# A change to a kernel

A Trainium2 kernel in raw Bass. Each change is traced through the code before it is run; then its result is given, and at the end why.

## The kernel

This version passes the check below. Parts that the changes do not touch are left out, as marked.

~~~python
import math
from contextlib import ExitStack
import concourse.bass as bass
from concourse import mybir
F32 = mybir.dt.float32
BF16 = mybir.dt.bfloat16
I32 = mybir.dt.int32
ALU = mybir.AluOpType
ACT = mybir.ActivationFunctionType
AX = mybir.AxisListType
P = 128
D = 128
HEADS = 8
# ... lines 14 to 19 left out
PS_BANKS = 8
BANK = 512
GROUP = BANK // P
def ceil_div(a, b):
    return -(-a // b)
# ... lines 25 to 29 left out
    def __init__(self, handle):
        self.handle, self.value = handle, 0
    def up(self):
        self.value += 1
        return self.handle
def build(nc, x_in, src_in, dst_in, attr_in, ew_in, dist_in, W0, b0, W1, b1, W2, b2,
          G1, c1, G2, c2, Wq, bq, Wk, bk, Wv, bv, Wo, bo, lam, Wl, bl, Wr, out):
    N = x_in.shape[0]
    E = src_in.shape[0]
    NB = ceil_div(N, P)
    NP = NB * P
    LAST = N - (NB - 1) * P
    NT = ceil_div(E, P)
    OVER = NT * P - E
    QUADS = 4
    NS = ceil_div(NT + NB - 1, QUADS * GROUP) * QUADS * GROUP
    SR = ceil_div(NS, P)
    SRW = SR * P
    QS = NS // QUADS
    WHOLE = (NT - 1) * P
    FIELDS = 5
    DST, BEFORE, AFTER, SRC, WEIGHT = range(FIELDS)
    groups = [(lo, min(NB, lo + GROUP)) for lo in range(0, NB, GROUP)]
    NGR = len(groups)
    ctx = ExitStack()
    with ctx:
        def sb(name, shape, dt=F32):
            return ctx.enter_context(nc.sbuf_tensor(name, shape, dt))
# ... lines 58 to 66 stand in the diff
        table = [nc.dram_tensor(f"table{i}", [NP, D], F32).ap() for i in range(2)]
        ident = sb("ident", [P, P])
        iota_f = sb("iota_f", [P, P])
        iota_b = sb("iota_b", [P, P], BF16)
        busy_rows = sb("busy_rows", [P, BANK], BF16)
        X = sb("X", [P, NB, D])
        QV = sb("QV", [P, NB, D])
        ACCW = 3 * 3 * HEADS
        SOFT = 3 * HEADS
        work = sb("work", [P, max(QUADS * NB * ACCW, 2 * NB * D)])
        AGG = work[:, 0:NB * D].rearrange("p (b d) -> p b d", b=NB)
        Y = work[:, NB * D:2 * NB * D].rearrange("p (b d) -> p b d", b=NB)
        soft_acc = work[:, 0:QUADS * NB * ACCW].rearrange("p (q b c) -> p q b c", q=QUADS, b=NB)
        rel_col = sb("rel_col", [P, SRW])
        end_col = sb("end_col", [P, SRW])
        ew_col = sb("ew_col", [P, SRW])
        src_col = sb("src_col", [P, SRW], I32)
# ... lines 84 to 91 stand in the diff
        dis = sb("dis", [P, NB])
        deg = sb("deg", [P, NB])
        inv_cnt = sb("inv_cnt", [P, NB])
        ln_mv = sb("ln_mv", [P, NB, 2])
        ln_rstd = sb("ln_rstd", [P, NB])
        ln_shift = sb("ln_shift", [P, NB])
        step_no = sb("step_no", [P, SR])
        part_no = sb("part_no", [P, 1])
# ... lines 100 to 105 stand in the diff
        SLOTS = 10
        HOTS = 4
        gath = sb("gath", [P, SLOTS, D])
        hot = sb("hot", [P, 2 * HOTS, P])
# ... lines 110 to 121 stand in the diff
        psum = ctx.enter_context(nc.psum_tensor("psum", [P, PS_BANKS, BANK], F32))
        first_last = pool[0:1, 0:2 * NT].bitcast(I32).rearrange("a (k t) -> a k t", k=2)
        DR = max(d for d in range(1, P + 1) if E % d == 0)
        DC = E // DR
# ... lines 126 to 138 left out
        plan_t = hot[0:PLAN * SR, 0, :].bitcast(I32)
        step_rows = work[:, 0:SR * FIELDS * P].bitcast(I32).rearrange("p (s f) -> p s f", s=SR)
        raw_field = step_rows.rearrange("p s (f e) -> p s f e", f=FIELDS)
        ew_f = step_rows.bitcast(F32).rearrange("p s (f e) -> p s f e", f=FIELDS)[:, :, WEIGHT, :]
# ... lines 143 to 152 stand in the diff
        parts = pool[:, 0:SRW * PARTS // 2].bitcast(BF16).rearrange("p (s k) -> p s k", k=PARTS)
        rest = pool[:, SRW * 2:SRW * 3]
# ... lines 155 to 164 left out
        for lo in range(0, NS, BY_VECTOR + BY_SCALAR):
# ... lines 166 to 169 left out
        DEG_HALVES = sum(len(b) > 0 for _, b in DEG_ROUNDS)
        tr = pool[:, 0:4 * BANK].rearrange("p (k n) -> p k n", k=4)
        stage = pool[:, 4 * BANK:8 * BANK].rearrange("p (k n) -> p k n", k=4)
        square = pool[:, 8 * BANK:9 * BANK]
# ... lines 174 to 180 stand in the diff
        def take(n, *shape):
            size = n * math.prod(shape)
# ... lines 183 to 202 left out
        ROUNDS = QS // GROUP
        NG = ROUNDS * QUADS
        B_ATTR, B_QS, B_QD, B_K, B_END, B_SUM = range(6)
        B_LOGIT = (6, 7)
        ON_VECTOR = 2
# ... lines 208 to 216 left out
        def bias_of(name, n):
            return spread(bias[:, BI[name], :].rearrange("p (a d) -> p a d", a=1), 1, n)
        def col_bc(col, lo, hi):
            return spread(col[:, lo:hi].rearrange("p (b a) -> p b a", a=1), 2, D)
# ... lines 221 to 228 left out
        lam_made = sem("lam_made")
        ends_loaded = sem("ends_loaded")
# ... lines 231 to 236 stand in the diff
        offsets_made = sem("offsets_made")
        offsets_turned = sem("offsets_turned")
        offsets_spread = sem("offsets_spread")
        plan_made = sem("plan_made")
        tile_idx_made = sem("tile_idx_made")
# ... lines 242 to 254 left out
        cols_made = sem("cols_made")
# ... lines 256 to 273 left out
        pass_sems = [sem(f"pass_{k}") for k in ("hot", "multiplied", "freed", "added")]
        class Norm:
            def __init__(self, nth):
                self.var, self.root, self.shift, self.normed = norm_sems
                self.before = nth * NGR
        class Dense:
            def __init__(self, nth):
# ... lines 281 to 304 stand in the diff
        runs_clear = sem("runs_clear")
        rel_here = [sem(f"rel_here{i}") for i in range(3)]
# ... lines 307 to 311 left out
        qsrc_turned = sem("qsrc_turned")
# ... lines 313 to 332 left out
        m_scaled = sem("m_scaled")
        num_scaled = sem("num_scaled")
# ... lines 335 to 341 stand in the diff
        out_stored = sem("out_stored")
        def group_steps(g):
            first = (g % QUADS) * QS + (g // QUADS) * GROUP
            return range(first, first + GROUP)
        def load_plan(kind, which, first, n, top, reason):
            return nc.values_load_multi_w_load_instructions(
                plan_reg[which:which + 1, first:first + n], engines=[kind], min_val=0, max_val=top,
                skip_runtime_bounds_check_because=reason)[1]
# ... lines 350 to 355 stand in the diff
                         allow_slow_non_contiguous=True).then_inc(ends_loaded, 16)
            sp.dma_start(first_last[:, 1, 0:NT - 1], flat_row[:, P - 1:WHOLE:P],
                         allow_slow_non_contiguous=True).then_inc(ends_loaded, 16)
            sp.dma_start(first_last[:, 1, NT - 1:NT], flat_row[:, E - 1:E]).then_inc(ends_loaded, 16)
            fields = edge_tiles.rearrange("t (f e) -> t f e", f=FIELDS)
            for field, flat in ((DST, dst_in), (SRC, src_in), (WEIGHT, ew_in.bitcast(I32))):
# ... lines 362 to 364 left out
                sp.dma_start(fields[NT - 1:NT, field, skip:P],
                             flat[E - P + skip:E].rearrange("(t e) -> t e", t=1)).then_inc(tiles_written, 16)
            before, after = fields[:, BEFORE, :], fields[:, AFTER, :]
            sp.dma_start(before[1:NT - 1, :], dst_in[P - 1:WHOLE - 1].rearrange("(t e) -> t e", e=P)).then_inc(tiles_written, 16)
            sp.dma_start(before[0:1, 1:P], dst_in[0:P - 1].rearrange("(t e) -> t e", t=1)).then_inc(tiles_written, 16)
            sp.dma_start(before[NT - 1:NT, :], dst_in[E - P - 1:E - 1].rearrange("(t e) -> t e", t=1)).then_inc(tiles_written, 16)
# ... lines 371 to 376 stand in the diff
            sp.dma_start(before[0:1, 0:1], minus_row[:, 0:1]).then_inc(tiles_written, 16)
            sp.dma_start(after[NT - 1:NT, P - 1:P], minus_row[:, 0:1]).then_inc(tiles_written, 16)
# ... lines 379 to 385 left out
            sp.dma_start(plan_reg[:, :], plan_rows[:, 0:NS]).then_inc(plan_loaded, 16)
            sp.wait_ge(masks_made, 1)
# ... lines 388 to 393 stand in the diff
            sp.dma_start(att_tiles[0:NT - 1, :], att_flat[0:WHOLE].rearrange("(t e) -> t e", e=P)).then_inc(att_tiled, 16)
            sp.dma_start(att_tiles[NT - 1:NT, :], att_flat[E - P:E].rearrange("(t e) -> t e", t=1)).then_inc(att_tiled, 16)
            sp.wait_ge(att_rows_here, 16 * SR)
            sp.dma_start(step_masks[2].rearrange("(s p) e -> p s e", p=P), att_rows).then_inc(att_masks_stored, 16)
            def store(dest, source, ready, before, which):
                for g, (lo, hi) in enumerate(groups):
                    sp.wait_ge(ready, before + g + 1)
                    sp.dma_start(dest[lo * P:hi * P, :].rearrange("(b p) d -> p b d", p=P),
                                 source[:, lo:hi, :]).then_inc(stored[which], 16)
# ... lines 403 to 410 stand in the diff
                whole = min(hi, NB - 1)
                if whole > lo:
# ... lines 413 to 457 left out
        def gpsimd(gp):
# ... lines 459 to 478 left out
            for i in range(SR):
                gp.indirect_dma_start(
                    out=step_rows[:, i, :], out_offset=None, in_=edge_tiles[:, :],
                    in_offset=bass.IndirectOffsetOnAxis(ap=tile_idx[:, i:i + 1], axis=0),
# ... lines 483 to 489 left out
            for i in range(SR):
                gp.indirect_dma_start(
                    out=att_rows[:, i, :], out_offset=None, in_=att_tiles[:, :],
                    in_offset=bass.IndirectOffsetOnAxis(ap=tile_idx[:, i:i + 1], axis=0),
                    bounds_check=NT - 1, oob_is_err=False).then_inc(att_rows_here, 16)
# ... lines 495 to 501 stand in the diff
            gp.wait_ge(norm_att.shift, norm_att.before + NGR)
            gp.memset(work[:, NB * D:], 0.0).then_inc(work_clear, 1)
            gp.wait_ge(q_dense.turned, q_dense.before + NGR)
            gp.wait_ge(norm_att.normed, norm_att.before + NGR)
# ... lines 506 to 511 stand in the diff
                    if n >= SLOTS:
                        gp.wait_ge(qsrc_turned, n - SLOTS + 1)
                    gp.indirect_dma_start(
                        out=q_src[:, n % SLOTS, :], out_offset=None, in_=table[0][:, :],
                        in_offset=bass.IndirectOffsetOnAxis(ap=src_col[:, s:s + 1], axis=0),
                        bounds_check=NP - 1, oob_is_err=False).then_inc(qsrc_here[n % SLOTS], 16)
            for q in range(QUADS):
                gp.wait_ge(m_scaled, q + 1)
                gp.tensor_tensor(soft_acc[:, q, :, 2 * SOFT:3 * SOFT], soft_acc[:, q, :, 2 * SOFT:3 * SOFT],
                                 soft_acc[:, q, :, 0:SOFT], ALU.mult).then_inc(num_scaled, 1)
            gathers(gp, 5, table[1], passes[4])
        def gathers(gp, which, source, steps):
# ... lines 524 to 536 stand in the diff
            for name in ("off", "dgap"):
                for lo in range(0, NT, BANK):
                    hi = min(NT, lo + BANK)
# ... lines 540 to 546 stand in the diff
            pe.wait_ge(masks_made, 1)
            for n, (arr, dest, lo, hi) in enumerate(COLS):
                if n >= 4:
                    pe.wait_ge(cols_made, n - 3)
                for i in range(lo, hi):
                    ins = pe.transpose(psum[:, n % 4, (i - lo) * P:(i - lo + 1) * P], arr[:, i, :], ident[:, :])
# ... lines 553 to 570 left out
            for n, (k, lo, hi) in enumerate(DEG_TURNS):
                if k > 0 and lo == 0:
                    pe.wait_ge(deg_t_made, n)
                    for i in range(SR):
                        ins = pe.matmul(psum[:, 2, 0:NB], deg_t[:, i, :], block_hot[:, i, :], start=(i == 0), stop=(i == SR - 1))
                    ins.then_inc(deg_summed, 1)
                for i in range(lo, hi):
                    ins = pe.transpose(psum[:, lo // GROUP, (i - lo) * P:(i - lo + 1) * P], deg_of[:, k, i * P:(i + 1) * P],
# ... lines 579 to 581 left out
            for i in range(SR):
                ins = pe.matmul(psum[:, 3, 0:NB], deg_t[:, i, :], block_hot[:, i, :], start=(i == 0), stop=(i == SR - 1))
            ins.then_inc(deg_summed, 1)
            pe.wait_ge(weights_loaded, WEIGHTS_LOADED)
            pe.wait_ge(dis_made, 1)
            for k, name in enumerate(["Wq", "Wk", "Wv", "Wo", "Wl", "Wr"]):
                if k >= 1:
# ... lines 589 to 611 stand in the diff
                given(g)
                for k, source in enumerate(sources):
                    if g >= 2:
                        pe.wait_ge(d.copied, d.before + (g - 2) * K + k + 1)
# ... lines 616 to 625 stand in the diff
                elif g == 0 and d.before:
                    pe.wait_ge(d.drained, d.before)
                for i in range(hi - lo):
                    for k, w in enumerate(names):
# ... lines 630 to 642 stand in the diff
                if g >= 1:
                    pe.wait_ge(attr_copied, g)
                for j in range(GROUP):
                    n = g * GROUP + j
# ... lines 647 to 689 left out
            def ends_sum(c):
# ... lines 691 to 697 left out
                for q in range(QUADS):
                    ins = pe.matmul(psum[:, B_SUM, q * ACCW:(q + 1) * ACCW].rearrange("p (k c) -> p k c", k=3),
# ... lines 700 to 706 left out
            for g in range(NG + 2 * QUADS + 2):
# ... lines 708 to 712 left out
                if g < NG:
                    logits(g)
                if 0 <= c < NG:
                    ends_sum(c)
# ... lines 717 to 723 stand in the diff
            for g in range(NGR):
                norm_root(act, norm_x, g)
            act.wait_ge(iota_b_made, 1)
            act.wait_ge(cols_made, len(COLS))
            for n, (_, by_scalar) in enumerate(DEG_ROUNDS):
# ... lines 729 to 733 left out
                for i, s in enumerate(by_scalar):
                    act.activation(hot_b[:, first + i, :], iota_b[:, :], ACT.Abs, scale=-1.0,
                                   bias=rel_col[:, s:s + 1]).then_inc(scalar_order.up(), 1)
# ... lines 737 to 739 left out
            for g in range(NGR):
                normalise(act, norm_x, AGG, g)
            act.wait_ge(deg_clamped, 1)
            act.activation(dis[:, :], dis[:, :], ACT.Sqrt).then_inc(deg_root, 1)
            for k, name in enumerate(["Wq", "Wk", "Wv", "Wo", "Wl", "Wr"]):
# ... lines 745 to 751 stand in the diff
                    normalise(act, norm_gin, AGG, g - 1)
            normalise(act, norm_gin, AGG, NGR - 1)
            dense_copies(act, gin_1, 1, ACT.Copy)
# ... lines 755 to 767 left out
            def again(g):
                lo, hi = groups[g]
                for b in range(lo, hi):
                    ins = act.activation(AGG[:, b, :], X[:, b, :], ACT.Relu, bias=ln_shift[:, b:b + 1], scale=ln_rstd[:, b:b + 1])
# ... lines 772 to 791 left out
        def normalise(act, norm, dest, g):
            lo, hi = groups[g]
            act.wait_ge(norm.shift, norm.before + g + 1)
# ... lines 795 to 801 stand in the diff
                for k in range(K):
                    act.wait_ge(d.turned, d.before + g * K + k + 1)
# ... lines 804 to 810 stand in the diff
                    copy(g + 1)
                if after:
                    after(g)
        def attention_scalar(act):
            def block_rows(g):
                blocks = load_blocks(mybir.EngineType.Activation, group_steps(g)[0], GROUP)
# ... lines 817 to 865 left out
            for g in range(NG + 2 * QUADS + 2):
# ... lines 867 to 875 left out
                part_round, part = divmod(g - 1, QUADS)
                if 1 <= part_round <= ROUNDS and part in (1, 2):
                    softmax_exp(part_round - 1, part)
        def vector(v):
            own = vector_order
            def settle():
                v.wait_ge(own.handle, own.value)
            v.wait_ge(iotas_made, 3)
            v.tensor_scalar(ident[:, :], iota_f[:, :], part_no[:, 0:1], None, ALU.is_equal).then_inc(ident_made, 1)
            v.tensor_copy(iota_b[:, :], iota_f[:, :]).then_inc(iota_b_made, 1)
# ... lines 886 to 891 stand in the diff
            v.wait_ge(weights_loaded, WEIGHTS_LOADED)
            v.tensor_scalar(lam_row, lam_row, lam_col[0:DR, 0:1], None, ALU.add).then_inc(lam_made, 1)
# ... lines 894 to 934 stand in the diff
                v.wait_ge(gin_2.drained, gin_2.before + g + 1)
                v.tensor_tensor(X[:, lo:hi, :], X[:, lo:hi, :], AGG[:, lo:hi, :], ALU.add).then_inc(own.up(), 1)
                norm_feed(v, norm_att, g)
            for g, (lo, hi) in enumerate(groups):
                v.wait_ge(q_dense.multiplied, q_dense.before + g + 1)
                v.tensor_tensor(QV[:, lo:hi, :], product_of(g), bias_of("bq", hi - lo), ALU.add).then_inc(q_dense.drained, 1)
            attention_vector(v)
            join_vector(v, own, settle)
            for g, (lo, hi) in enumerate(groups):
                v.wait_ge(v_dense.multiplied, v_dense.before + g + 1)
                v.tensor_tensor(QV[:, lo:hi, :], product_of(g), bias_of("bv", hi - lo), ALU.add).then_inc(v_dense.drained, 1)
                v.wait_ge(v_dense.drained, v_dense.before + g + 1)
                for b in range(lo, hi):
                    by_head = QV[:, b, :].rearrange("p (h d) -> p h d", h=HEADS)
                    ins = v.tensor_tensor(by_head, by_head,
                                          spread(score[:, b, :].rearrange("p (h a) -> p h a", a=1), 2, HEAD_DIM), ALU.mult)
                ins.then_inc(v_weighted, 1)
            for g, (lo, hi) in enumerate(groups):
# ... lines 953 to 955 left out
                v.tensor_tensor(st, product_of(g), bias_of("bo", n), ALU.add).then_inc(o_dense.drained, 1)
                v.wait_ge(o_dense.drained, o_dense.before + g + 1)
                v.scalar_tensor_tensor(st, st, SLOPE, st, ALU.mult, ALU.max).then_inc(own.up(), 1)
                settle()
                v.tensor_tensor(X[:, lo:hi, :], X[:, lo:hi, :], st, ALU.add).then_inc(own.up(), 1)
# ... lines 961 to 972 stand in the diff
                st = stage[:, g % 4, 0:n * P].rearrange("p (b d) -> p b d", b=n)
                v.wait_ge(square_root, g + 1)
                v.reciprocal(nrm[:, lo:hi], nrm[:, lo:hi]).then_inc(own.up(), 1)
                settle()
# ... lines 977 to 990 stand in the diff
                v.tensor_tensor(sq, st, st, ALU.mult).then_inc(own.up(), 1)
                settle()
                v.tensor_reduce(nrm[:, lo:hi], sq, AX.X, ALU.add).then_inc(own.up(), 1)
                settle()
# ... lines 995 to 1001 stand in the diff
        def plan_vector(v, own, settle):
# ... lines 1003 to 1030 left out
            for i in range(SR):
# ... lines 1032 to 1036 left out
                v.scalar_tensor_tensor(step_junk, off_all, step_no[:, i:i + 1], dgap_all, ALU.is_le, ALU.mult,
                                       accum_out=block_of[:, i:i + 1]).then_inc(own.up(), 1)
            settle()
            v.tensor_scalar(tile_of[:, :], tile_of[:, :], -1.0, None, ALU.add).then_inc(own.up(), 1)
# ... lines 1041 to 1046 stand in the diff
            v.wait_ge(plan_turned, 1)
            v.tensor_copy(plan_t[:, :], psum[0:PLAN * SR, 4, 0:P]).then_inc(plan_t_made, 1)
        def step_rows_vector(v, own, settle):
            v.wait_ge(step_rows_here, 16 * SR)
# ... lines 1051 to 1056 stand in the diff
            settle()
            v.tensor_scalar(rel, rel, -1.0, float(P), ALU.max, ALU.min).then_inc(own.up(), 1)
            settle()
            v.tensor_scalar(valid, rel, 0.0, None, ALU.is_ge).then_inc(own.up(), 1)
# ... lines 1061 to 1142 left out
        def norm_begin(v, norm, g):
            lo, hi = groups[g]
            for b in range(lo, hi):
                ins = v.bn_stats(ln_stat[:, b, :], X[:, b, :])
            ins.then_inc(vector_order.up(), 1)
            v.wait_ge(vector_order.handle, vector_order.value)
            for b in range(lo, hi):
                ins = v.bn_aggr(ln_mv[:, b, :], ln_stat[:, b, :])
# ... lines 1151 to 1160 left out
        def norm_feed(v, norm, g):
            v.wait_ge(vector_order.handle, vector_order.value)
            norm_begin(v, norm, g)
            if g >= 1:
# ... lines 1165 to 1189 stand in the diff
                if g >= 2:
                    v.wait_ge(qdst_expanded, GROUP * (g - 1))
                v.tensor_scalar(expand[:, g % 2, :], rel_all[:, g % 3, :].bitcast(BF16), part_no[:, 0:1], None,
                                ALU.is_equal).then_inc(expanded, 1)
# ... lines 1194 to 1206 left out
            def settle(value):
                v.wait_ge(own.handle, value)
# ... lines 1209 to 1342 left out
        args.append(nc.dram_tensor(name, a.shape, mybir.dt.from_np(a.dtype), kind="ExternalInput").ap())
    out = nc.dram_tensor("out", arrays["x"].shape, F32, kind="ExternalOutput").ap()
    build(nc, *args, out)
    result = run_bass_kernel_spmd(nc, [arrays], core_ids=[0])
    return result.results[0]["out"]
~~~

## The check

Each version is built for the chip and then run in the instruction-level simulator with its race detector on. The run must end, and the outputs must be finite and agree with the reference within bounds. A version can fail by a data race, a semaphore race, a deadlock, NaN or inf, wrong values, a read of memory that it has not written, or a refusal by the build. The simulator fills memory that was never written with NaN and refuses most reads of bytes that still belong to an earlier tile. The race detector takes semaphore waits and drains, with what follows from them, as order. Queue order serves between TensorE's matmuls and transposes, except in the row-tile case below; on another engine it does not order a compute instruction's write after an earlier compute instruction's read, whatever the distance. It also counts as data races, when nothing orders them, two engines on one PSUM bank and 32-partition quadrant, reads included; two matmuls from different row tiles of one tiling mode into one bank and quadrant; and two Pool instructions in which different Q7 cores both read or both write the same 16 partitions, the cores being counted from each operand's start partition. A wait on an engine's compute instruction covers its earlier compute instructions. Most reads of SBUF or PSUM bytes last written under another tensor's name are refused, padding included.

## Change 1, to the kernel above

~~~diff
--- before.py
+++ after.py
@@ -58,9 +58,12 @@
         def sem(name):
             return ctx.enter_context(nc.semaphore(name))
         edge_tiles = nc.dram_tensor("edge_tiles", [NT, FIELDS * P], I32).ap()
-        PLAN = 2
+        PLAN = 3
+        PS = NT + NB - 1
         plan_rows = nc.dram_tensor("plan_rows", [PLAN, SRW], I32).ap()
         rel_rows = nc.dram_tensor("rel_rows", [SRW, P], BF16).ap()
+        src_steps = nc.dram_tensor("src_steps", [P, SRW], I32).ap()
+        src_tiles = nc.dram_tensor("src_tiles", [P, SRW], I32).ap()
         att_flat = nc.dram_tensor("att_flat", [E], F32).ap()
         att_tiles = nc.dram_tensor("att_tiles", [NT, P], F32).ap()
         step_masks = nc.dram_tensor("step_masks", [3, SRW, P], F32).ap()
@@ -84,8 +87,9 @@
         plan_reg = sb("plan_reg", [PLAN, NS], I32)
         weights = sb("weights", [P, 11, P])
         WI = {n: i for i, n in enumerate(["W0", "W1", "W2", "G1", "G2", "Wq", "Wk", "Wv", "Wo", "Wl", "Wr"])}
-        bias = sb("bias", [P, 9, P])
-        BI = {n: i for i, n in enumerate(["b0", "b1", "b2", "c1", "c2", "bq", "bv", "bo", "bl"])}
+        bias = sb("bias", [P, 7, P])
+        BI = {n: i for i, n in enumerate(["b2", "c1", "c2", "bq", "bv", "bo", "bl"])}
+        gcn_bias = sb("gcn_bias", [P, 2])
         bk_col = sb("bk_col", [P, 1])
         lam_col = sb("lam_col", [P, 1])
         head_sum = sb("head_sum", [P, 3, 32])
@@ -100,6 +104,7 @@
         tile_of = sb("tile_of", [P, SR])
         block_of = sb("block_of", [P, SR])
         tile_idx = sb("tile_idx", [P, SR], I32)
+        tile_slot = sb("tile_slot", [P, SR], I32)
         plan_cols = sb("plan_cols", [P, PLAN, SR])
         base_of = sb("base_of", [P, SR])
         forced = sb("forced", [P, SR])
@@ -110,12 +115,13 @@
         ones_row = hot[0:1, 1, :]
         minus_row = hot[0:1, 2, :].bitcast(I32)
         BATCH = 4
-        FREE = 8
+        FREE = 4
         RING = 64
         HOT_RING = 16
         AHEAD = 6
         SUM_BANKS = PS_BANKS - 1
-        KEEP_BUSY = 3
+        KEEP_BUSY = 2
+        NBATCH = RING // BATCH
         ln_stat = hot[:, HOTS:, :].rearrange("p a b -> p (a b)")[:, 0:NB * 6].rearrange("p (b k) -> p b k", k=6)
         NX = 15880
         pool = sb("pool", [P, NX])
@@ -143,10 +149,13 @@
         def rows_f(k):
             return pool[:, k * SRW:(k + 1) * SRW].rearrange("p (s e) -> p s e", s=SR)
         rel, valid, start, endr, lmask, srcf, tmp = (rows_f(k) for k in range(7))
+        step_src = pool[:, 7 * SRW:8 * SRW].bitcast(I32)
+        tile_src = Y.rearrange("p b d -> p (b d)")[:, 0:SRW].rearrange("p (s e) -> p s e", s=SR)
+        tile_src_i = tile_src.bitcast(I32)
         att_rows = rows_f(8)
         rel_b = pool[:, 9 * SRW:9 * SRW + SRW // 2].bitcast(BF16).rearrange("p (s e) -> p s e", s=SR)
         COLS = [(arr, dest, lo, min(SR, lo + GROUP))
-                for arr, dest in ((rel, rel_col), (ew_f, ew_col), (srcf, src_col), (endr, end_col))
+                for arr, dest in ((rel, rel_col), (ew_f, ew_col), (tile_src, src_col), (endr, end_col), (srcf, step_src))
                 for lo in range(0, SR, GROUP)]
         PARTS = 4
         PER = BANK // PARTS
@@ -174,7 +183,7 @@
         nrm = ln_shift
         gath_ring = pool[:, 9 * BANK:9 * BANK + RING * D].rearrange("p (k d) -> p k d", k=RING)
         hot_ring = pool[:, 9 * BANK + RING * D:9 * BANK + (RING + HOT_RING) * D].rearrange("p (k d) -> p k d", k=HOT_RING)
-        assert 9 * BANK + (RING + HOT_RING) * D <= NX and NS % RING == 0 and RING % FREE == 0
+        assert 9 * BANK + (RING + HOT_RING) * D <= NX and RING >= NB + FREE and RING & (RING - 1) == 0
         q_src = gath
         SLOT2 = 8
         used = [0]
@@ -231,6 +240,11 @@
         tiles_written = sem("tiles_written")
         x_loaded = sem("x_loaded")
         weights_loaded = sem("weights_loaded")
+        src_clear = sem("src_clear")
+        src_loaded = sem("src_loaded")
+        src_kept = sem("src_kept")
+        src_steps_here = sem("src_steps_here")
+        src_tiles_here = sem("src_tiles_here")
         WEIGHTS_LOADED = 16 * (11 + 9 + 2)
         TILES_WRITTEN = 16 * (6 + 5 + 2 + (1 if OVER else 0))
         dist_loaded = sem("dist_loaded")
@@ -281,24 +295,35 @@
                 self.turned, self.copied, self.multiplied, self.drained = dense_sems
                 self.before = nth * NGR
         class Pass:
-            def __init__(self, nth):
+            def __init__(self, nth, tail_banks):
                 self.hot, self.multiplied, self.freed, self.added = pass_sems
-                self.before = nth * NS
+                self.nth, self.before, self.tail_banks = nth, nth * PS, tail_banks
             def product(self, s):
-                t = self.before + s
-                if t % FREE == FREE - 1:
-                    return self.freed, t // FREE + 1
-                return self.multiplied, t - t // FREE + 1
+                freed = self.nth * (PS // FREE) + (s + 1) // FREE
+                if s % FREE == FREE - 1:
+                    return self.freed, freed
+                return self.multiplied, self.before + s + 1 - freed
+            def slot_free(self, t):
+                steps = t + FREE - 1 - RING + NB - 1 + 1
+                return self.nth * (PS // FREE) + ceil_div(steps, FREE) if steps > 0 else 0
+            def bank(self, s):
+                return s % SUM_BANKS if s < NT else self.tail_banks[(s - NT) % len(self.tail_banks)]
+            def lead(self, s):
+                return (SUM_BANKS if s < NT else len(self.tail_banks)) - 1
+            def group_added(self, g):
+                return self.before + NT + groups[g][1] - 1
         norm_x, norm_gin, norm_att, norm_sage = (Norm(i) for i in range(4))
         gcn = [Dense(i) for i in range(3)]
         gin_1, gin_2, q_dense, v_dense, o_dense, sage_dense = (Dense(3 + i) for i in range(6))
-        passes = [Pass(i) for i in range(5)]
-        batch_here = [sem(f"batch_here{i}") for i in range(RING // BATCH)]
-        def batch_value(nth, s):
-            return 16 * BATCH * (nth * (NS // RING) + s // RING + 1)
+        passes = [Pass(i, (7, 6, 2, 3)) for i in range(4)] + [Pass(4, (7, 6))]
+        batch_here = [sem(f"batch_here{i}") for i in range(NBATCH)]
+        def batch_value(nth, t):
+            of_sem = t // BATCH % NBATCH
+            def tiles_to(end):
+                return sum(min(BATCH, NT - lo) for lo in range(of_sem * BATCH, end, RING))
+            return 16 * (nth * tiles_to(NT) + tiles_to(t + 1))
         qsrc_here = [sem(f"qsrc_here{i}") for i in range(SLOTS)]
         gcn_started = sem("gcn_started")
-        gcn_biased = sem("gcn_biased")
         stored = [sem(f"stored{i}") for i in range(6)]
         work_clear = sem("work_clear")
         soft_clear = sem("soft_clear")
@@ -335,7 +360,6 @@
         score_made = sem("score_made")
         norm_v_normed = sem("norm_v_normed")
         v_weighted = sem("v_weighted")
-        mean_made = sem("mean_made")
         squares_made = sem("squares_made")
         square_root = sem("square_root")
         result_made = sem("result_made")
@@ -350,6 +374,8 @@
         def load_blocks(kind, first, n):
             return load_plan(kind, 0, first, n, NB - 1, "the plan takes the smaller of the block and the last block")
         REGS = 16
+        STAGE_AT = 6
+        DRAIN_AT = 14
         def sync(sp):
             flat_row = dst_in.rearrange("(a e) -> a e", a=1)
             sp.dma_start(first_last[:, 0, 0:NT], flat_row[:, 0:WHOLE + 1:P],
@@ -371,6 +397,15 @@
             sp.dma_start(after[0:NT - 1, :], dst_in[1:WHOLE + 1].rearrange("(t e) -> t e", e=P)).then_inc(tiles_written, 16)
             sp.dma_start(after[NT - 1:NT, 0:P - 1],
                          dst_in[E - P + 1:E].rearrange("(t e) -> t e", t=1)).then_inc(tiles_written, 16)
+            full = (NT - 1) // P
+            sp.dma_start(tile_src_i[:, 0:full, :],
+                         src_in[0:full * P * P].rearrange("(s p e) -> p s e", p=P, e=P)).then_inc(src_loaded, 16)
+            sp.wait_ge(src_clear, 1)
+            sp.dma_start(tile_src_i[0:NT - 1 - full * P, full, :],
+                         src_in[full * P * P:WHOLE].rearrange("(p e) -> p e", e=P)).then_inc(src_loaded, 16)
+            last = NT - 1 - full * P
+            sp.dma_start(tile_src_i[last:last + 1, full, :],
+                         src_in[E - P:E].rearrange("(p e) -> p e", p=1)).then_inc(src_loaded, 16)
             sp.wait_ge(minus_made, 1)
             if OVER:
                 sp.dma_start(fields[NT - 1:NT, DST, 0:OVER], minus_row[:, 0:OVER]).then_inc(tiles_written, 16)
@@ -388,6 +423,9 @@
             for k, arr in enumerate((lmask, start)):
                 sp.dma_start(step_masks[k].rearrange("(s p) e -> p s e", p=P), arr).then_inc(masks_stored, 16)
             sp.dma_start(rel_rows.rearrange("(s p) e -> p s e", p=P), rel_b).then_inc(masks_stored, 16)
+            sp.wait_ge(cols_made, len(COLS))
+            sp.dma_start(src_steps, step_src).then_inc(src_kept, 16)
+            sp.dma_start(src_tiles, src_col[:, :]).then_inc(src_kept, 16)
             sp.wait_ge(pow_made, 1)
             sp.dma_start(att_flat.rearrange("(p c) -> p c", p=DR), dist_sb).then_inc(pow_stored, 16)
             sp.wait_ge(pow_stored, 16)
@@ -403,8 +441,13 @@
             for layer in range(3):
                 store(table[layer % 2], Y, gcn[layer].drained, gcn[layer].before, layer)
             store(table[1], AGG, norm_gin.normed, norm_gin.before, 3)
+            sp.wait_ge(src_kept, 32)
+            sp.wait_ge(passes[3].added, passes[3].before + PS)
+            sp.dma_start(src_col[:, :], src_steps).then_inc(src_steps_here, 16)
             store(table[0], QV, q_dense.drained, q_dense.before, 4)
             attention_sync(sp)
+            sp.wait_ge(qsrc_turned, NG * GROUP)
+            sp.dma_start(src_col[:, :], src_tiles).then_inc(src_tiles_here, 16)
             store(table[1], Y, norm_sage.normed, norm_sage.before, 5)
             for g, (lo, hi) in enumerate(groups):
                 sp.wait_ge(result_made, g + 1)
@@ -495,7 +538,7 @@
             for layer in range(3):
                 for g, (lo, hi) in enumerate(groups):
                     gp.wait_ge(gcn[layer].drained, gcn[layer].before + g + 1)
-                    gp.tensor_copy(AGG[:, lo:hi, :], Y[:, lo:hi, :]).then_inc(gcn_started, 1)
+                    gp.tensor_tensor(AGG[:, lo:hi, :], Y[:, lo:hi, :], col_bc(dis, lo, hi), ALU.mult).then_inc(gcn_started, 1)
                 gathers(gp, layer, table[layer % 2], passes[layer])
             gathers(gp, 3, table[1], passes[3])
             gp.wait_ge(gin_2.multiplied, gin_2.before + NGR)
@@ -506,6 +549,7 @@
             gp.memset(work[:, NB * D // 2:NB * D], 0.0).then_inc(soft_clear, 1)
             gp.wait_ge(stored[4], 16 * NGR)
             gp.wait_ge(runs_clear, 3)
+            gp.wait_ge(src_steps_here, 16)
             for g in range(NG):
                 for j, s in enumerate(group_steps(g)):
                     n = g * GROUP + j
@@ -524,13 +568,16 @@
             gp.wait_ge(stored[which], 16 * NGR)
             if which == 0:
                 gp.wait_ge(att_masks_stored, 16)
-            for s in range(NS):
-                if s % FREE == 0 and s >= RING:
-                    gp.wait_ge(steps.freed, (steps.before + s - RING) // FREE + 1)
+                gp.wait_ge(src_kept, 32)
+            if which == 5:
+                gp.wait_ge(src_tiles_here, 16)
+            for t in range(NT):
+                if t % FREE == 0 and t >= RING - NB:
+                    gp.wait_ge(steps.freed, steps.slot_free(t))
                 gp.indirect_dma_start(
-                    out=gath_ring[:, s % RING, :], out_offset=None, in_=source[:, :],
-                    in_offset=bass.IndirectOffsetOnAxis(ap=src_col[:, s:s + 1], axis=0)
-                    ).then_inc(batch_here[s % RING // BATCH], 16)
+                    out=gath_ring[:, t % RING, :], out_offset=None, in_=source[:, :],
+                    in_offset=bass.IndirectOffsetOnAxis(ap=src_col[:, t:t + 1], axis=0)
+                    ).then_inc(batch_here[t // BATCH % NBATCH], 16)
         def tensor(pe):
             pe.wait_ge(offsets_made, 1)
             bank = 0
@@ -540,7 +587,7 @@
                     pe.matmul(psum[:, bank, 0:hi - lo], ones_row[:, 0:P], row[name][:, lo:hi], start=True,
                               stop=True).then_inc(offsets_turned, 1)
                     bank += 1
-            pe.wait_ge(plan_made, 2)
+            pe.wait_ge(plan_made, PLAN)
             pe.wait_ge(ident_made, 1)
             pe.transpose(psum[0:PLAN * SR, 4, 0:P], plan_cols[:, :, :].rearrange("p k s -> p (k s)"),
                          ident[:, :]).then_inc(plan_turned, 1)
@@ -589,23 +636,24 @@
                     pe.wait_ge(w_t_made, k)
                 pe.transpose(psum[:, k % 4, 0:P], weights[:, WI[name], :], ident[:, :]).then_inc(w_turned, 1)
             pe.wait_ge(w_t_made, 6)
-            for layer, w in enumerate(("W0", "W1", "W2")):
-                if layer == 0:
-                    dense(pe, gcn[0], [AGG], [w], lambda g: pe.wait_ge(norm_x.normed, norm_x.before + g + 1))
-                else:
-                    dense(pe, gcn[layer], [AGG], [w], lambda g, layer=layer: pe.wait_ge(gcn_biased, NGR * (layer - 1) + g + 1))
-                products(pe, passes[layer])
-            products(pe, passes[3])
-            dense(pe, gin_1, [AGG], ["G1"], lambda g: pe.wait_ge(passes[3].added, passes[3].before + NS))
+            def complete(steps):
+                return lambda g: pe.wait_ge(steps.added, steps.group_added(g))
+            dense(pe, gcn[0], [AGG], ["W0"], lambda g: pe.wait_ge(norm_x.normed, norm_x.before + g + 1))
+            products(pe, passes[0], dense_stages(pe, gcn[1], [AGG], ["W1"], complete(passes[0])))
+            products(pe, passes[1], dense_stages(pe, gcn[2], [AGG], ["W2"], complete(passes[1])))
+            products(pe, passes[2])
+            products(pe, passes[3], dense_stages(pe, gin_1, [AGG], ["G1"], complete(passes[3])))
             dense(pe, gin_2, [Y], ["G2"], lambda g: pe.wait_ge(gin_1.drained, gin_1.before + g + 1))
             dense(pe, q_dense, [AGG], ["Wq"], lambda g: pe.wait_ge(norm_att.normed, norm_att.before + g + 1))
             attention_tensor(pe)
             pe.wait_ge(score_made, 1)
             dense(pe, v_dense, [AGG], ["Wv"], lambda g: pe.wait_ge(norm_v_normed, g + 1))
             dense(pe, o_dense, [QV], ["Wo"], lambda g: pe.wait_ge(v_weighted, g + 1))
-            products(pe, passes[4])
-            dense(pe, sage_dense, [AGG, Y], ["Wl", "Wr"], lambda g: pe.wait_ge(mean_made, g + 1))
+            products(pe, passes[4], dense_stages(pe, sage_dense, [AGG, Y], ["Wl", "Wr"], complete(passes[4])))
         def dense(pe, d, sources, names, given):
+            for stage_of in dense_stages(pe, d, sources, names, given):
+                stage_of()
+        def dense_stages(pe, d, sources, names, given):
             K = len(sources)
             def turn(g):
                 lo, hi = groups[g]
@@ -616,10 +664,8 @@
                     for i in range(hi - lo):
                         ins = pe.transpose(psum[:, 2 * k + g % 2, i * P:(i + 1) * P], source[:, lo + i, :], ident[:, :])
                     ins.then_inc(d.turned, 1)
-            turn(0)
-            for g, (lo, hi) in enumerate(groups):
-                if g + 1 < NGR:
-                    turn(g + 1)
+            def multiply(g):
+                lo, hi = groups[g]
                 pe.wait_ge(d.copied, d.before + (g + 1) * K)
                 if g >= 2:
                     pe.wait_ge(d.drained, d.before + g - 1)
@@ -630,13 +676,28 @@
                         ins = pe.matmul(psum[:, 4 + g % 2, i * P:(i + 1) * P], tr[:, 2 * k + g % 2, i * P:(i + 1) * P],
                                         weights[:, WI[w], :], start=(k == 0), stop=(k == K - 1))
                 ins.then_inc(d.multiplied, 1)
-        def products(pe, steps):
-            for s in range(NS):
-                for _ in range(KEEP_BUSY):
-                    pe.matmul(psum[:, SUM_BANKS, :], iota_b[:, :], busy_rows[:, :], start=True, stop=True)
+            def stage_at(k):
+                if k < NGR:
+                    turn(k)
+                if k >= 1:
+                    multiply(k - 1)
+            return [lambda k=k: stage_at(k) for k in range(NGR + 1)]
+        def products(pe, steps, then=()):
+            then = list(then)
+            for s in range(PS):
+                if s % REGS == 0:
+                    slots = load_plan(mybir.EngineType.PE, 2, s, REGS, RING - 1, "the plan takes the tile modulo RING")
+                if s < NT:
+                    for _ in range(KEEP_BUSY):
+                        pe.matmul(psum[:, SUM_BANKS, :], iota_b[:, :], busy_rows[:, :], start=True, stop=True)
                 pe.wait_ge(steps.hot, steps.before + s + 1)
-                pe.matmul(psum[:, s % SUM_BANKS, 0:D], hot_ring[:, s % HOT_RING, :], gath_ring[:, s % RING, :], start=True,
+                pe.matmul(psum[:, steps.bank(s), 0:D], hot_ring[:, s % HOT_RING, :],
+                          gath_ring[:, bass.ds(slots[s % REGS], 1), :].rearrange("p a d -> p (a d)"), start=True,
                           stop=True).then_inc(steps.product(s)[0], 1)
+                if then and s >= NT + STAGE_AT and (s - NT - STAGE_AT) % GROUP == 0:
+                    then.pop(0)()
+            for stage_of in then:
+                stage_of()
         def attention_tensor(pe):
             def turn_group(g):
                 two = g % 2
@@ -717,7 +778,9 @@
         def scalar(act):
             for name, w in dict(W0=W0, W1=W1, W2=W2, G1=G1, G2=G2, Wq=Wq, Wk=Wk, Wv=Wv, Wo=Wo, Wl=Wl, Wr=Wr).items():
                 act.dma_start(weights[:, WI[name], :], w).then_inc(weights_loaded, 16)
-            for name, b in dict(b0=b0, b1=b1, b2=b2, c1=c1, c2=c2, bq=bq, bv=bv, bo=bo, bl=bl).items():
+            for k, b in enumerate((b0, b1)):
+                act.dma_start(gcn_bias[:, k:k + 1], b.rearrange("(d a) -> d a", a=1)).then_inc(weights_loaded, 16)
+            for name, b in dict(b2=b2, c1=c1, c2=c2, bq=bq, bv=bv, bo=bo, bl=bl).items():
                 act.dma_start(bias[:, BI[name], :], spread(b.rearrange("(a d) -> a d", a=1), 0, P)).then_inc(weights_loaded, 16)
             act.dma_start(lam_col[:, :], spread(lam.rearrange("(a d) -> a d", a=1), 0, P)).then_inc(weights_loaded, 16)
             act.dma_start(bk_col[:, :], bk.rearrange("(d a) -> d a", a=1)).then_inc(weights_loaded, 16)
@@ -745,7 +808,8 @@
                 act.wait_ge(w_turned, k + 1)
                 act.activation(weights[:, WI[name], :], psum[:, k % 4, 0:P], ACT.Copy).then_inc(w_t_made, 1)
             for layer in range(3):
-                dense_copies(act, gcn[layer], 1, ACT.Copy if layer == 0 else ACT.Relu)
+                dense_copies(act, gcn[layer], 1, ACT.Copy if layer == 0 else ACT.Relu,
+                             bias=gcn_bias[:, layer - 1:layer] if layer else 0.0)
             for g in range(NGR):
                 norm_root(act, norm_gin, g)
                 if g >= 1:
@@ -795,7 +859,7 @@
             for b in range(lo, hi):
                 ins = act.activation(dest[:, b, :], X[:, b, :], ACT.Relu, bias=ln_shift[:, b:b + 1], scale=ln_rstd[:, b:b + 1])
             ins.then_inc(norm.normed, 1)
-        def dense_copies(act, d, K, func, after=None):
+        def dense_copies(act, d, K, func, after=None, bias=0.0):
             def copy(g):
                 lo, hi = groups[g]
                 n = hi - lo
@@ -804,7 +868,7 @@
                     if g >= 2 and k == 0:
                         act.wait_ge(d.multiplied, d.before + g - 1)
                     b = 2 * k + g % 2
-                    act.activation(tr[:, b, 0:n * P], psum[:, b, 0:n * P], func).then_inc(d.copied, 1)
+                    act.activation(tr[:, b, 0:n * P], psum[:, b, 0:n * P], func, bias=bias).then_inc(d.copied, 1)
             copy(0)
             for g in range(NGR):
                 if g + 1 < NGR:
@@ -886,6 +950,7 @@
             v.memset(busy_rows[:, :], 1.0)
             v.memset(ones_row[:, :], 1.0)
             v.memset(minus_row[:, :], -1).then_inc(minus_made, 1)
+            v.memset(tile_src[:, (NT - 1) // P, :], 0.0).then_inc(src_clear, 1)
             v.memset(X[:, NB - 1, :], 0.0).then_inc(x_tail_clear, 1)
             v.memset(lam_row, 0.0).then_inc(own.up(), 1)
             settle()
@@ -894,41 +959,34 @@
             plan_vector(v, own, settle)
             step_rows_vector(v, own, settle)
             degrees_vector(v, own, settle)
-            for layer in range(3):
-                def bias_add(g):
-                    lo, hi = groups[g]
-                    if g == 0:
-                        v.wait_ge(passes[layer - 1].added, passes[layer - 1].before + NS)
-                    for i in range(lo, hi):
-                        ins = v.scalar_tensor_tensor(AGG[:, i, :], AGG[:, i, :], dis[:, i:i + 1], bias[:, BI[f"b{layer - 1}"], :],
-                                                     ALU.mult, ALU.add)
-                    ins.then_inc(gcn_biased, 1)
-                if layer > 0:
-                    bias_add(0)
-                    bias_add(1)
-                for g, (lo, hi) in enumerate(groups):
-                    if layer > 0 and g + 2 < NGR:
-                        bias_add(g + 2)
-                    v.wait_ge(gcn[layer].multiplied, gcn[layer].before + g + 1)
-                    v.tensor_tensor(Y[:, lo:hi, :], product_of(g), col_bc(dis, lo, hi), ALU.mult).then_inc(gcn[layer].drained, 1)
-                v.wait_ge(gcn_started, NGR * (layer + 1))
-                v.wait_ge(gcn[layer].multiplied, gcn[layer].before + NGR)
-                sums(v, layer, passes[layer], True)
-            v.wait_ge(passes[2].added, passes[2].before + NS)
-            for g, (lo, hi) in enumerate(groups):
-                for i in range(lo, hi):
-                    ins = v.scalar_tensor_tensor(AGG[:, i, :], AGG[:, i, :], dis[:, i:i + 1], bias[:, BI["b2"], :], ALU.mult, ALU.add)
-                ins.then_inc(own.up(), 1)
+            def gcn_drain(layer, g):
+                lo, hi = groups[g]
+                v.wait_ge(gcn[layer].multiplied, gcn[layer].before + g + 1)
+                v.tensor_tensor(Y[:, lo:hi, :], product_of(g), col_bc(dis, lo, hi), ALU.mult).then_inc(gcn[layer].drained, 1)
+            def gcn_out(g):
+                lo, hi = groups[g]
+                v.wait_ge(passes[2].added, passes[2].group_added(g))
+                v.tensor_tensor(AGG[:, lo:hi, :], AGG[:, lo:hi, :], bias_of("b2", hi - lo), ALU.add).then_inc(own.up(), 1)
                 settle()
                 v.scalar_tensor_tensor(X[:, lo:hi, :], AGG[:, lo:hi, :], 0.0, X[:, lo:hi, :], ALU.max,
                                        ALU.add).then_inc(own.up(), 1)
                 norm_feed(v, norm_gin, g)
+            def gin_drain(g):
+                lo, hi = groups[g]
+                v.wait_ge(gin_1.multiplied, gin_1.before + g + 1)
+                v.tensor_tensor(Y[:, lo:hi, :], product_of(g), bias_of("c1", hi - lo), ALU.add).then_inc(gin_1.drained, 1)
+            for g in range(NGR):
+                gcn_drain(0, g)
+            for layer in range(3):
+                v.wait_ge(gcn_started, NGR * (layer + 1))
+                v.wait_ge(gcn[layer].multiplied, gcn[layer].before + NGR)
+                if layer < 2:
+                    sums(v, passes[layer], ew_col, dis, DRAIN_AT, lambda g, layer=layer: gcn_drain(layer + 1, g))
+                else:
+                    sums(v, passes[layer], ew_col, dis, STAGE_AT, gcn_out)
             v.wait_ge(stored[3], 16 * NGR)
             v.wait_ge(norm_gin.normed, norm_gin.before + NGR)
-            sums(v, 3, passes[3], True)
-            for g, (lo, hi) in enumerate(groups):
-                v.wait_ge(gin_1.multiplied, gin_1.before + g + 1)
-                v.tensor_tensor(Y[:, lo:hi, :], product_of(g), bias_of("c1", hi - lo), ALU.add).then_inc(gin_1.drained, 1)
+            sums(v, passes[3], ew_col, None, DRAIN_AT, gin_drain)
             for g, (lo, hi) in enumerate(groups):
                 v.wait_ge(gin_2.multiplied, gin_2.before + g + 1)
                 v.tensor_tensor(AGG[:, lo:hi, :], product_of(g), bias_of("c2", hi - lo), ALU.add).then_inc(gin_2.drained, 1)
@@ -961,12 +1019,6 @@
                 norm_feed(v, norm_sage, g)
             v.memset(AGG, 0.0).then_inc(own.up(), 1)
             settle()
-            sums(v, 4, passes[4], False)
-            def mean(g):
-                lo, hi = groups[g]
-                if g == 0:
-                    v.wait_ge(passes[4].added, passes[4].before + NS)
-                v.tensor_tensor(AGG[:, lo:hi, :], AGG[:, lo:hi, :], col_bc(inv_cnt, lo, hi), ALU.mult).then_inc(mean_made, 1)
             def result(g):
                 lo, hi = groups[g]
                 n = hi - lo
@@ -977,14 +1029,11 @@
                 v.tensor_tensor(st, st, col_bc(nrm, lo, hi), ALU.mult).then_inc(own.up(), 1)
                 settle()
                 v.tensor_tensor(X[:, lo:hi, :], X[:, lo:hi, :], st, ALU.add).then_inc(result_made, 1)
-            mean(0)
-            mean(1)
-            for g, (lo, hi) in enumerate(groups):
+            def sage_drain(g):
+                lo, hi = groups[g]
                 n = hi - lo
                 st = stage[:, g % 4, 0:n * P].rearrange("p (b d) -> p b d", b=n)
                 sq = square[:, 0:n * P].rearrange("p (b d) -> p b d", b=n)
-                if g + 2 < NGR:
-                    mean(g + 2)
                 v.wait_ge(sage_dense.multiplied, sage_dense.before + g + 1)
                 v.tensor_tensor(st, product_of(g), bias_of("bl", n), ALU.add).then_inc(sage_dense.drained, 1)
                 v.wait_ge(sage_dense.drained, sage_dense.before + g + 1)
@@ -995,7 +1044,9 @@
                 v.tensor_scalar(nrm[:, lo:hi], nrm[:, lo:hi], NORM_EPS * NORM_EPS, None, ALU.max).then_inc(squares_made, 1)
                 if g > 0:
                     result(g - 1)
-            result(NGR - 1)
+                if g == NGR - 1:
+                    result(g)
+            sums(v, passes[4], None, inv_cnt, DRAIN_AT, sage_drain)
         def product_of(g):
             lo, hi = groups[g]
             return psum[:, 4 + g % 2, 0:(hi - lo) * P].rearrange("p (b d) -> p b d", d=D)
@@ -1041,6 +1092,10 @@
             v.tensor_tensor(block_of[:, :], block_of[:, :], step_no[:, :], ALU.add).then_inc(own.up(), 1)
             settle()
             v.tensor_copy(tile_idx[:, :], tile_of[:, :]).then_inc(tile_idx_made, 1)
+            v.wait_ge(tile_idx_made, 1)
+            v.tensor_scalar(tile_slot[:, :], tile_idx[:, :], RING - 1, None, ALU.bitwise_and).then_inc(own.up(), 1)
+            settle()
+            v.tensor_copy(plan_cols[:, 2, :], tile_slot[:, :]).then_inc(plan_made, 1)
             v.tensor_scalar(plan_cols[:, 0, :], block_of[:, :], float(NB - 1), None, ALU.min).then_inc(plan_made, 1)
             v.tensor_scalar(plan_cols[:, 1, :], tile_of[:, :], float(P), float(E - P), ALU.mult, ALU.min).then_inc(plan_made, 1)
             v.tensor_scalar(base_of[:, :], block_of[:, :], float(P), None, ALU.mult).then_inc(own.up(), 1)
@@ -1051,6 +1106,8 @@
             settle()
             v.tensor_copy(tmp, raw_field[:, :, DST, :]).then_inc(own.up(), 1)
             v.tensor_copy(srcf, raw_field[:, :, SRC, :]).then_inc(own.up(), 1)
+            v.wait_ge(src_loaded, 48)
+            v.tensor_copy(tile_src, tile_src_i).then_inc(own.up(), 1)
             settle()
             for i in range(SR):
                 v.tensor_scalar(rel[:, i, :], tmp[:, i, :], base_of[:, i:i + 1], None, ALU.subtract).then_inc(own.up(), 1)
@@ -1165,25 +1222,35 @@
                 norm_end(v, norm, g - 1)
             if g == NGR - 1:
                 norm_end(v, norm, g)
-        def sums(v, nth, steps, weighted):
+        def sums(v, steps, weight, scale, then_at, then):
             v.wait_ge(plan_loaded, 16)
-            for s in range(NS + AHEAD):
-                if s < NS:
-                    if s % BATCH == 0:
-                        v.wait_ge(batch_here[s % RING // BATCH], batch_value(nth, s))
+            added, groups_done = 0, 0
+            for s in range(PS + SUM_BANKS):
+                while added < PS and (s >= PS or added < s - steps.lead(s)):
+                    if added % REGS == 0:
+                        blocks = load_blocks(mybir.EngineType.DVE, added, REGS)
+                    v.wait_ge(*steps.product(added))
+                    if added >= 1:
+                        v.wait_ge(steps.added, steps.before + added)
+                    into = AGG[:, bass.ds(blocks[added % REGS], 1), :]
+                    part = psum[:, steps.bank(added), 0:D].rearrange("p (a d) -> p a d", a=1)
+                    if scale is None:
+                        v.tensor_tensor(into, into, part, ALU.add).then_inc(steps.added, 1)
+                    else:
+                        v.scalar_tensor_tensor(into, part, scale[:, bass.ds(blocks[added % REGS], 1)], into, ALU.mult,
+                                               ALU.add).then_inc(steps.added, 1)
+                    added += 1
+                if s < PS:
+                    if s < NT and s % BATCH == 0:
+                        v.wait_ge(batch_here[s // BATCH % NBATCH], batch_value(steps.nth, s))
                     v.tensor_scalar(hot_ring[:, s % HOT_RING, :], iota_f[:, :], rel_col[:, s:s + 1],
-                                    ew_col[:, s:s + 1] if weighted else None, ALU.is_equal,
-                                    ALU.mult if weighted else ALU.bypass).then_inc(steps.hot, 1)
-                a = s - AHEAD
-                if a >= 0:
-                    if a % REGS == 0:
-                        blocks = load_blocks(mybir.EngineType.DVE, a, REGS)
-                    v.wait_ge(*steps.product(a))
-                    if a >= 1:
-                        v.wait_ge(steps.added, steps.before + a)
-                    into = AGG[:, bass.ds(blocks[a % REGS], 1), :]
-                    v.tensor_tensor(into, into, psum[:, a % SUM_BANKS, 0:D].rearrange("p (a d) -> p a d", a=1),
-                                    ALU.add).then_inc(steps.added, 1)
+                                    weight[:, s:s + 1] if weight is not None else None, ALU.is_equal,
+                                    ALU.mult if weight is not None else ALU.bypass).then_inc(steps.hot, 1)
+                    if s >= NT + then_at and (s - NT - then_at) % GROUP == 0:
+                        then(groups_done)
+                        groups_done += 1
+            for g in range(groups_done, NGR):
+                then(g)
         def attention_vector(v):
             def expand_one_hot(g):
                 v.wait_ge(rel_here[g % 3], 16 * (g // 3 + 1))
~~~

### Trace

1. Hunks in order.
 - PLAN becomes 3 and PS = NT + NB - 1; new DRAM `src_steps` and `src_tiles`.
 - `bias` shrinks to 7 rows and `gcn_bias` [P, 2] appears; `tile_slot` is new.
 - FREE goes 8 to 4, KEEP_BUSY 3 to 2, and NBATCH is added.
 - `step_src` sits at pool 7*SRW and `tile_src` inside Y; COLS gains a fifth array.
 - `src_*` semaphores arrive; `gcn_biased` and `mean_made` go.
 - Pass counts PS steps and gains banks, lead, `slot_free` and `group_added`; `batch_value` counts tiles.
 - SP loads the tiled sources, saves `src_steps` and `src_tiles`, and reloads `src_col` twice.
 - Pool seeds AGG with Y*dis and gathers NT tiles instead of NS steps.
 - TensorE reads ring slots from plan row 2 and runs dense stages in a pass's tail.
 - ScalarE gives the copies a bias. VectorE scales at the add and drains dense groups inside `sums`.

2. Counters. `product(s)` for nth = 0: s = 0 gives (multiplied, 1); s = 3 gives (freed, 1); s = 4 gives freed = 5//4 = 1, so (multiplied, 4). For nth = 1 the base is PS//4 freed and PS - PS//4 multiplied, which `self.before + s + 1 - freed` matches even when PS is not a multiple of 4. `batch_value` at t = 0 is 64; at t = 64 it is 128; a short last batch enters through `min(BATCH, NT - lo)`, and each later pass adds `tiles_to(NT)`. The counts are consistent.

3. Does a gather overwrite a slot still in use? Tile u is last used at step u + NB - 1 at the latest, since a step is at most tile + block. The gather of t..t+3 replaces tiles up to t+3-64, so steps up to t+3-64+NB-1 must be done; `slot_free` counts exactly that many, rounded up to fours. Can this block for ever? The steps needed number t - 61 + NB, which is at most t after rounding because of `RING >= NB + FREE`, so only tiles already issued are needed. At the start of a pass, `stored[which]` follows the last dense group of the previous pass, which follows all PS adds. Both directions hold.

4. Dense stages in the tail, NT + 6 + 4k. `turn(k)` waits for added NT + 4k + 3. VectorE has issued at least s - 3 adds before hot s, so at hot NT + 4k + 6 it has issued NT + 4k + 3: enough. `gcn_drain(g)` comes at NT + 14 + 4g, while TensorE issues `multiply(g)` after step NT + 10 + 4g, whose hot tile is already made. `gcn_out` at NT + 6 + 4g waits for NT + 4g + 3, which is met exactly. Groups left over are run after the loop. No cycle appears.

5. Buffers across layers. Y of the next layer is written in the tail of pass 0: the store of the old Y precedes the gathers through `stored[which]`, VectorE has waited on `batch_here`, and Pool's read is covered by `gcn_started`. AGG of group g is replaced by Pool after `drained` g, which follows `turned` g, which follows `group_added(g)`. Later adds go only to later blocks. The order holds.

6. Arithmetic. AGG = Y*dis plus dis times each sum equals dis*(sum + Y), then bias and Relu. After the transpose the features lie on partitions, so `gcn_bias[:, layer - 1:layer]` is the right per-partition operand. b2 is added in `gcn_out`, and SAGE scales by inv_cnt at the add. The values are unchanged.

7. Banks. For s < NT the bank is s % 7 with lead 6, so step s - 7 is added before hot s. In the tail the banks are 7, 6, 2, 3 with lead 3. Does hot NT + 1 follow the last reader of bank 6? By then adds up to NT - 3 are issued; step NT - 1 or NT - 2 uses bank 6 when NT % 7 is 0 or 6. Likewise bank 2 at NT + 2, when adds reach NT - 2, conflicts if NT % 7 is 3. At NT + 3 all are added. For the pass with (7, 6) the lead is 1, and at NT + 1 adds reach NT - 1: clean. NT is not printed, so this is a possible bank race, not a settled one.

8. `src_col` reloads. The first waits for `passes[3].added` to reach the end and for `src_kept`, so pass 3's gathers are over; Pool then waits on `src_steps_here`. The second waits on `qsrc_turned`, after the last q gather, and pass 4 waits on `src_tiles_here`. The saves precede gath_ring through `src_kept` 32 in pass 0. These closures are in the printed lines.

9. `tile_src`. The memset clears slab (NT-1)//P and the DMAs fill 0..full. If SR exceeds full + 1, the slab after it is unwritten before `v.tensor_copy(tile_src, tile_src_i)`. NT and NB are not printed, so this stays conditional too. The copy in place is element on element at equal size, so the halves read by two ports do not cross.

10. The moved read of `plan_reg`. The writer is the SP DMA `sp.dma_start(plan_reg[:, :], plan_rows[:, 0:NS]).then_inc(plan_loaded, 16)`. TensorE's new reader is `slots = load_plan(mybir.EngineType.PE, 2, s, REGS, ...)` at s = 0, placed before `pe.wait_ge(steps.hot, steps.before + s + 1)`. Does anything TensorE waited for earlier follow `plan_loaded`? VectorE's wait, `v.wait_ge(plan_loaded, 16)`, is at the head of `sums`. VectorE enters `sums` after `gcn_drain(0, g)` for every group, `gcn_started` and `multiplied`.

11. What TensorE had by then: `weights_loaded`, `dis_made`, `w_t_made` and the first dense's `norm_x.normed`, `copied` and `drained` up to NGR - 2. All come from before `sums`. SP issues the load and goes on to `masks_made` without waiting for it in the printed lines, and the Trainium skill's DMA page says that only the full completion count shows that data has landed. The hot wait that would carry `plan_loaded` comes after the first register load.

12. Could a left-out line close it? Parts of `tensor`, of the SP queue and of `degrees_vector` are not printed. The old TensorE code in the printed part needed no plan before attention, so nothing printed puts a wait there. From s = 16 on, earlier hot waits cover the loads; only the first load of pass 0 is bare.

13. Weighing. The bare first load of plan row 2 on TensorE, against the SP DMA into `plan_reg`, has no order on any schedule by the printed lines, and needs no particular NT. It comes ahead of the tail-bank conflict, which depends on NT % 7 and is also a race. In time the DMA is probably done long before, so values would be right, but for such a pair the detector counts only waits and drains, with what follows from them. The forecast is a data race on `plan_reg`.

Verdict before the run: it fails with a data race (chance of passing: 30 in 100).

### Result

The version failed with a data race.

~~~text
PsumBankConflict: PSUM bank conflict (core 0): PE WRITE(psum) and the earlier DVE READ(psum) both use PSUM bank 7, partitions 0-31, and nothing orders them: the earlier instruction is DVE instruction #6043 and engine PE is only synchronized with DVE instructions through #6042.
Prior Instruction I-42539 : DVE TensorScalarPtr out=[dt.float32@work_set:R[DVE_tmp_42537][[14112, 128], [1, 128]]] in=[dt.float32@psum_set+3584:[[4096, 128], [1, 128]], dt.float32@dis_set:R[DVE_tmp_42542][[49, 128], [1, 1]], dt.float32@work_set:R[DVE_tmp_42537][[14112, 128], [1, 128]]] op0=AluOpType.mult reverse0=False op1=AluOpType.add reverse1=False apply_transpose=False is_tensor_scalar_addr=False is_scalar_tensor_tensor=True is_tensor_tensor_scan=False negate_second_output=False  update:S[pass_added]++1
Current Instruction I-131076 :  PE Matmult out=[dt.float32@psum_set+3584:[[4096, 128], [1, 512]]] in=[dt.bfloat16@busy_rows_set:[[512, 128], [1, 512]], dt.bfloat16@iota_b_set:[[128, 128], [1, 128]]] start_tensor_calc=True stop_tensor_calc=True tile_size=(128, 128) tile_position=(0, 0) 
~~~

## Trying a fix

The message names TensorE's `busy_rows` matmul writing bank 7 (3584 = 7 * 512) against VectorE instruction #6043, a sum's add scaled by `dis`. The change put bank 7 into `tail_banks`. With NB = 49, the width of `dis`, pass 2's tail has 48 steps, and step NT + 44 uses bank 7. With lead 3, VectorE adds it only after making hot NT + 47, the last hot wait TensorE passes in that pass. Passes 0, 1 and 3 are followed by dense stages whose last `turn` waits for all PS adds; `products(pe, passes[2])` has none. Pass 3's first busy matmuls precede its first hot wait, so nothing orders them. TensorE needs all of pass 2's adds. A wait between the two calls supplies that and keeps the tail banks and overlap.

~~~diff
--- before.py
+++ after.py
@@ -643,4 +643,5 @@
             products(pe, passes[1], dense_stages(pe, gcn[2], [AGG], ["W2"], complete(passes[1])))
             products(pe, passes[2])
+            pe.wait_ge(passes[2].added, passes[2].before + PS)
             products(pe, passes[3], dense_stages(pe, gin_1, [AGG], ["G1"], complete(passes[3])))
             dense(pe, gin_2, [Y], ["G2"], lambda g: pe.wait_ge(gin_1.drained, gin_1.before + g + 1))
~~~

The wait counts 3 * PS adds, so every read of the tail banks precedes pass 3's busy matmuls. It cannot block: all of pass 2's products are already issued, and `gcn_out` needs nothing from TensorE beyond them. Later adds come after the counted ones on VectorE. The first three passes ran before the message, which speaks against the trace's other suspicions. Attention's left-out lines and pass 4's two-bank tail with its SAGE stages may still hide a fault. Chance of passing: 74 in 100.

The patched version passed the check.

The run confirms that the added wait orders the reported pair and that the whole version passes; it was not run on a chip. The patch cures the fault. "TensorE needs all of pass 2's adds" is false: bank 7 needs only those through NT + 44, and the last three read banks 6, 2 and 3. So "keeps the tail banks and overlap" is partly false: pass 3's first busy matmuls can no longer overlap those three adds.

## Why change 1 failed

The PSUM rule decides: a TensorE write and a VectorE read of one bank and quadrant need a semaphore between them, whatever the addresses. Before the change no product used bank 7: they took `s % SUM_BANKS`, which ends at 6, so the busy matmuls shared it with no add. A chip could be harmed: the Trainium skill's PSUM page says such a pair raises `PSUM_COLLISION` when the two run at the same time, and the busy matmul can overwrite the unread product.

The trace in hindsight. The trace's verdict, a data race, came true by another cause. Steps 10 to 13 rested on `plan_reg`, but the patched version keeps that first load as it was and passes. What orders it is not printed, and step 12 admitted left-out lines.

Step 7 misses the `KEEP_BUSY` writes to bank 7 at the next pass's start. Its "when NT % 7 is 0 or 6" is false: step NT - 2 uses bank 6 when NT % 7 is 1, so the cases are 0 or 1. That possible conflict and step 9's unwritten slab stand unchanged in the patched version, which did not trip on them at these sizes. Step 3's "follows the last dense group of the previous pass" is false for pass 3: pass 2 has no dense group, and `stored[3]` follows `norm_gin.normed`, which does come after all its adds.

To carry over. When a change gives a PSUM bank a reader on another engine, list every other writer of that bank, dummy matmuls included, and check the first writes of the next phase against the last reads of the one before.
